# A change to a kernel

A Trainium2 kernel in raw Bass for eight cores. Each change is traced through the code before it is run; then its result is given, and at the end why.

## The inputs

From the reference program:

~~~python
kernel_name = 'mk_seq_preln_d2_jaxref_1024_bb2b7e'
~~~

The reference program's inputs, by name, type and shape, before any split over the cores:

~~~text
L0_attn_x: float32 [8, 2048, 1024]
L0_attn_Wz: float32 [1024, 1024]
L0_attn_bz: float32 [1024]
L0_attn_Wh: float32 [1024, 1024]
L0_attn_bh: float32 [1024]
L0_attn_gamma: float32 [1024]
L0_attn_beta: float32 [1024]
L0_ffn_W_fc: float32 [4096, 1024]
L0_ffn_b_fc: float32 [4096]
L0_ffn_A_fc: float32 [16, 1024]
L0_ffn_B_fc: float32 [4096, 16]
L0_ffn_W_proj: float32 [1024, 4096]
L0_ffn_b_proj: float32 [1024]
L0_ffn_A_proj: float32 [16, 4096]
L0_ffn_B_proj: float32 [1024, 16]
L1_attn_time_decay: float32 [1024]
L1_attn_time_first: float32 [1024]
L1_attn_time_mix_k: float32 [1, 1, 1024]
L1_attn_time_mix_v: float32 [1, 1, 1024]
L1_attn_time_mix_r: float32 [1, 1, 1024]
L1_attn_Wk: float32 [1024, 1024]
L1_attn_Wv: float32 [1024, 1024]
L1_attn_Wr: float32 [1024, 1024]
L1_attn_Wo: float32 [1024, 1024]
L1_ffn_weight: float32 [1024, 1024]
L1_ffn_aux_weight1: float32 [1024, 1024]
L1_ffn_aux_weight2: float32 [1024, 1024]
L1_ffn_bias: float32 [1024]
~~~

## The kernel

This version passes the check below. Parts that the changes do not touch are left out, as marked.

~~~python
import numpy as np
import concourse.bass as bass
import concourse.mybir as mybir
from concourse.bass_utils import run_bass_kernel_spmd
F32 = mybir.dt.float32
BF16 = mybir.dt.bfloat16
AF = mybir.ActivationFunctionType
OP = mybir.AluOpType
AX = mybir.AxisListType
P = 128
D = 1024
KT = 8
N = 512
NT = 4
T = N * NT
LN_EPS = 1e-5
MAGIC = 12582912.0
R_LOW = 40.0
KB = 1024
STEPS = 14
LNEXP = "natural_log_exp_and_others"
SIGM = "sigmoid_and_others"
GELU = "gelu_and_others"
NO = (0,) * STEPS
HALF = (slice(0, 4), slice(4, 8))
LN1_AT = {0: {0: range(0, 4), 1: range(4, 8)}, 1: {3: range(0, 4), 4: range(4, 8)}, 2: {5: range(0, 4), 6: range(4, 8)}}
ROW1_AT = {0: 2, 1: 5, 2: 7}
NORM1_AT = {0: {3: (0,), 4: (1,), 5: (2,), 6: (3,)}, 1: {6: (0,), 7: (1,), 8: (2,), 9: (3,)}, 2: {8: (0, 1), 9: (2,), 10: (3,)}}
# ... lines 29 to 40 stand in the diff
    if r < 16:
        return "fc", hf, 16 * hf + r, 8 * hf + r // 4
    return "pr", hf, r - 16, 8 * hf + 4 + (r - 16) // 2
def plan():
    quant, ff, n, i, step = {}, {}, 0, 0, 0
    while n < 64 or i < 48:
        t, s = divmod(step, STEPS) if step < NT * STEPS else (NT, step - NT * STEPS)
        q = QUANT.get(t, NO)[s] if t < NT else POST_Q
        f = FFCAP.get(t, NO)[s] if t < NT else POST_F
        before = i
        quant[t, s], ff[t, s] = [], []
        while q and n < 64 and (n < 12 or before > max(k for k in range(48) if group(k)[3] == n // 4 - 3)):
            quant[t, s].append(n)
            n, q = n + 1, q - 1
        have = n if t == NT else n - len(quant[t, s])
        while f and i < 48 and 4 * group(i)[3] + 3 < have:
            ff[t, s].append(i)
            i, f = i + 1, f - 1
        step += 1
    return quant, ff, max(s for t, s in ff if t == NT) + 1
def max_of(c):
    w, r = divmod(c, 32)
# ... lines 63 to 69 stand in the diff
    def __init__(self, nc, name, by, known):
        self.sem = nc.alloc_semaphore(name)
        self.by = by
        self.known = known
        self.count = {}
        self.total = 0
    def mark(self, *key):
        self.total += self.by
        self.count[key] = self.total
        return self.sem
    def at(self, *key):
        return self.sem, (self.known[key] if self.known is not None else self.by)
    def end(self):
        return self.sem, (max(self.known.values()) if self.known is not None else self.by)
class Gate:
    def __init__(self, e):
        self.e = e
        self.met = {}
    def wait_ge(self, sem, val):
        if self.met.get(sem.name, 0) < val:
            self.e.wait_ge(sem, val)
            self.met[sem.name] = val
class Ring:
    def __init__(self, banks):
        self.free = [(b, None) for b in banks]
        self.bank = {}
    def take(self, *key):
        b, before = self.free.pop(0)
        self.bank[key] = b
        return b, before
    def give(self, *key):
        self.free.append((self.bank[key], key))
def program(nc, known):
    def din(name, shape, dt=F32):
        return nc.dram_tensor(name, shape, dt, kind="ExternalInput").ap()
    def dint(name, shape):
        return nc.dram_tensor(name, shape, BF16, kind="Internal").ap()
# ... lines 107 to 124 left out
    def at(name, off, shape, dt):
        return nc.alloc_sbuf_tensor_at(name, shape, dt, offset=base + off)
# ... lines 127 to 155 left out
    NUM = [at("NUM%d" % i, oQS + 2 * KB * i, [P, N], F32) for i in range(4)]
    DEN = [at("DEN%d" % i, oLO + 2 * KB * i, [P, N], F32) for i in range(4)]
# ... lines 158 to 183 left out
    tw, vw, sw, gw, yw = Gate(te), Gate(ve), Gate(se), Gate(ge), Gate(sy)
    XIN = {(t, h): ev("xin%d%d" % (t, h), 16) for t in range(NT) for h in range(2)}
# ... lines 186 to 202 left out
    RED, MXALL, QSC = ev("reduced"), ev("max_all"), ev("scale")
# ... lines 204 to 230 left out
    PC, PL, PSC = ev("comp_mm"), ev("lora_mm"), ev("scale_mm")
# ... lines 232 to 234 left out
    L, F = Ring((0, 1, 2, 3)), Ring((6, 7))
    emptied = {"z": GC, "h": G_, "comp": CE, "lora": QW, "scale": QSC, "fc": HMD, "pr": X2,
               "k": EKD, "v": KVM, "r": ERL, "wo": X3, "last": YO, "mean": ROWA, "sq": VAR}
    quant_at, ff_at, post = plan()
    stream = {}
    def xin_ready(t, kk):
        return XIN[t, kk // 4].at()
# ... lines 242 to 244 left out
    def pr_chunk(t, hf, m):
        return 16 * t + 8 * hf + 4 + m // 2
    def ffn_w_used(g):
        t, j = divmod(g, 16)
        hf, i = divmod(j, 8)
        return PFC.at(t, 16 * hf + 4 * i + 3) if i < 4 else PPR.at(t, hf, 2 * (i - 4) + 1)
# ... lines 251 to 253 left out
    def pe():
        sq = [0, 3]
        turn = [None]
        def bank(ring, kind, *key):
            b, before = ring.take(kind, *key)
            if before is not None:
                tw.wait_ge(*emptied[before[0]].at(*before[1:]))
            return ps(b)
        def stat(kind, t, kk, pool_sq=False):
            i = sq[0] % sq[1]
            sq[0] += 1
            if kk == 0:
                tw.wait_ge(*CONST.at())
                if kind in ("l3", "l4"):
                    bank(L, "mean", kind, t)
                    bank(L, "sq", kind, t)
                elif (kind, t) != PAIR_ORDER[0]:
                    bk, bt = PAIR_ORDER[PAIR_ORDER.index((kind, t)) - 1]
                    if bk == "h":
                        tw.wait_ge(*HMUL.at(bt, KT - 1))
                    elif bk == "x":
                        tw.wait_ge(*XH.at(bt, 1))
                    elif bt == 0:
                        tw.wait_ge(*XH.at("ln1", 1))
                    else:
                        tw.wait_ge(*ROWA.at("l", bt))
                        tw.wait_ge(*VAR.at("l", bt))
            bs, bq = stat_banks(kind, t)
            tw.wait_ge(*SQ.at(kind, t, kk))
            if pool_sq:
                tw.wait_ge(*SQG.at(kk))
            te.matmul(bs, ONES[:], SQC[i][:], start=(kk == 0), stop=(kk == KT - 1))
            te.matmul(bq, ONES[:], SQQ[i][:], start=(kk == 0), stop=(kk == KT - 1)).then_inc(PST.mark(kind, t, kk), 1)
            if kind in ("l3", "l4") and kk == KT - 1:
                L.give("mean", kind, t)
                L.give("sq", kind, t)
        def gate(t, m):
            ms = slice(m * P, (m + 1) * P)
            tw.wait_ge(*WZD[m // 4].at())
            b = bank(L, "z", t, m)
            for kk in range(KT):
                if t == 0:
                    tw.wait_ge(*XH.at("ln1", kk // 4))
                else:
                    tw.wait_ge(*XN1.at(t, kk // 2))
                ins = te.matmul(b, WZb[:, kk, ms], XB[t % 2][:, kk, :], start=(kk == 0), stop=(kk == KT - 1))
            ins.then_inc(PZ.mark(t, m), 1)
            tw.wait_ge(*WHD[m // 4].at())
            b = bank(L, "h", t, m)
            for kk in range(KT):
                ins = te.matmul(b, WHb[:, kk, ms], XB[t % 2][:, kk, :], start=(kk == 0), stop=(kk == KT - 1))
            ins.then_inc(PH.mark(t, m), 1)
            L.give("z", t, m)
            L.give("h", t, m)
        def comp(i):
            r, h = (i % 16) // 2, i % 2
            hs = slice(h * N, (h + 1) * N)
            if i < 16:
                tw.wait_ge(*A1D.at())
                tw.wait_ge(*A2D.at())
                lw, rw = A1b, A2b
            else:
                tw.wait_ge(*W1D.at())
                tw.wait_ge(*CE.at(14 + h))
                lw, rw = W1b, PPb
            b = bank(F, "comp", i)
            for kk in range(KT):
                ins = te.matmul(b, lw[:, kk, r * P:(r + 1) * P], rw[:, kk, hs], start=(kk == 0), stop=(kk == KT - 1))
            ins.then_inc(PC.mark(i), 1)
            F.give("comp", i)
        def scale(w):
            tw.wait_ge(*MXC.at(w))
            b = bank(L, "scale", w)
            te.matmul(b[:, 0:1], ONE1[:], MX[0:1, 33:34], start=True, stop=True).then_inc(PSC.mark(w), 1)
            L.give("scale", w)
        def lora(n):
            j, u = divmod(n, 4)
            hf, i = divmod(j, 8)
            if i < 4:
                c = 4 * hf + i
                tw.wait_ge(*LSC.at("fc"))
                rows = slice(32 * (c // 2), 32 * (c // 2) + 16)
                b0 = D + (c % 2) * N
                for h in range(2):
                    a0 = (2 * u + h) * P
                    b = bank(F, "lora", n, h)
                    te.matmul(b, LOR[rows, a0:a0 + P], LOR[rows, b0:b0 + N], start=True, stop=True).then_inc(PL.mark(n, h), 1)
                    F.give("lora", n, h)
            else:
                tw.wait_ge(*LSC.at("pr"))
                b0 = 3 * D + (i - 4) * 256
                for h in range(2):
                    b = bank(F, "lora", n, h)
                    for e in range(2):
                        fb = 16 * hf + 4 * u + 2 * h + e
                        rows = slice(32 * (fb // 8), 32 * (fb // 8) + 16)
                        a0 = 2 * D + (fb % 8) * P
                        ins = te.matmul(b[:, 256 * e:256 * e + 256], LOR[rows, a0:a0 + P], LOR[rows, b0:b0 + 256],
                                        start=True, stop=True)
                    ins.then_inc(PL.mark(n, h), 1)
                    F.give("lora", n, h)
# ... lines 355 to 357 left out
        def fc(t, f):
            g = fc_chunk(t, f)
            w = ffn_w(g)[:].rearrange("p (k c) -> p k c", k=KT)
            fs = slice((f % 4) * P, (f % 4) * P + P)
            tw.wait_ge(*(XH.at(0, 1) if t == 0 else XFD.at(t)))
            ring = L if t == 0 else F
            b = bank(ring, "fc", t, f)
            for kk in range(KT):
                ins = te.matmul(b, w[:, kk, fs], XF[:, kk, :], start=(kk == 0), stop=(kk == KT - 1))
            ins.then_inc(PFC.mark(t, f), 1)
            ring.give("fc", t, f)
            if f % 4 == 3:
                give_back(g)
            if f == 31 and t + 1 < NT:
                stream[turn[0]].append(("xf", t + 1))
        def pr(t, hf, m):
            g = pr_chunk(t, hf, m)
            w = ffn_w(g)[:].rearrange("p (k c) -> p k c", k=16)
            os_ = slice((m % 2) * P, (m % 2) * P + P)
            ring = L if t == 0 else F
            b = bank(ring, "pr", t, hf, m)
            for kk in range(16):
                tw.wait_ge(*HMD.at(t, 16 * hf + kk))
                ins = te.matmul(b, w[:, kk, os_], HM[:, kk, :], start=(kk == 0), stop=(kk == 15))
            ins.then_inc(PPR.mark(t, hf, m), 1)
            ring.give("pr", t, hf, m)
            if m % 2 == 1:
                give_back(g)
        def give_back(g):
            if 16 <= g + 3 < 16 * NT:
                stream[turn[0]].append(("fp", g + 3))
# ... lines 389 to 391 left out
        def l1_give(n):
            if 10 <= n + 3 < 12 * NT:
                stream[turn[0]].append(("l1", n + 3))
        def kvr(v, m):
# ... lines 396 to 398 left out
            for j, (done, kind) in enumerate(((PK, "k"), (PV, "v"), (PR_, "r"))):
                b = bank(L, kind, v, m)
                for kk in range(KT):
                    ins = te.matmul(b, w[:, kk, j * P:(j + 1) * P], XM[j][:, kk, :], start=(kk == 0), stop=(kk == KT - 1))
                ins.then_inc(done.mark(v, m), 1)
            for kind in "krv":
                L.give(kind, v, m)
            l1_give(n)
        def wo(v, m):
            n = 12 * v + 8 + m // 4
            w = l1_w(n)[:].rearrange("p (k c) -> p k c", k=KT)
            b = bank(L, "wo", v, m)
            for kk in range(KT):
                tw.wait_ge(*RW.at(v, kk))
                ins = te.matmul(b, w[:, kk, (m % 4) * P:(m % 4) * P + P], RWb[:, kk, :], start=(kk == 0), stop=(kk == KT - 1))
            ins.then_inc(PWO.mark(v, m), 1)
            L.give("wo", v, m)
            if m % 4 == 3:
                l1_give(n)
        def last(v, m):
            n = 12 * v + 10 + m // 4
            w = l1_w(n)[:].rearrange("p (k c) -> p k c", k=KT)
            b = bank(L, "last", v, m)
            for kk in range(KT):
                tw.wait_ge(*X4.at(v, kk // 4))
                ins = te.matmul(b, w[:, kk, (m % 4) * P:(m % 4) * P + P], RWb[:, kk, :], start=(kk == 0), stop=(kk == KT - 1))
            ins.then_inc(PLA.mark(v, m), 1)
            L.give("last", v, m)
            if m % 4 == 3:
                l1_give(n)
        for kk in range(KT):
            stat("l", 0, kk, kk % 2 == 0)
        gate(0, 0)
        ncomp, nfill, ended = 0, 0, []
        for t in range(NT + 1):
            for s in range(STEPS if t < NT else post):
                turn[0] = (t, s)
                stream[t, s] = []
# ... lines 437 to 456 stand in the diff
                    L.free.append((4, None))
# ... lines 458 to 472 stand in the diff
                        fc(0, num)
                    else:
# ... lines 475 to 480 stand in the diff
            stream[t] = []
            def fcs(a, b):
                for f in range(a, b):
                    if t < NT:
                        fc(t, f)
            def prs(hf, a, b):
                for m in range(a, b):
                    if t < NT:
                        pr(t, hf, m)
                        if hf == 1 and m >= 2:
                            stat("l3", t, m - 2)
            fcs(0, 2)
            stat("l3", v, 6)
            stat("l3", v, 7)
            fcs(2, 16)
            prs(0, 0, 4)
            for m in range(0, KT, 2):
                kvr(v, m)
                kvr(v, m + 1)
                prs(0, 4 + m // 2, 5 + m // 2)
            fcs(16, 20)
            for m in range(KT):
                wo(v, m)
                if m >= 2:
                    stat("l4", v, m - 2)
            fcs(20, 21)
            stat("l4", v, 6)
            stat("l4", v, 7)
# ... lines 509 to 512 left out
    def bank_of(kind, *key):
        ring = F if kind in ("comp", "lora") or kind in ("fc", "pr") and key[0] > 0 else L
        return ps(ring.bank[(kind,) + key])
    def stat_banks(kind, t):
        if kind in ("l3", "l4"):
            return bank_of("mean", kind, t), bank_of("sq", kind, t)
        return ps(4), ps(5)
    def dve():
# ... lines 521 to 552 left out
        def h_sub(t):
            bs, _ = stat_banks("h", t)
# ... lines 555 to 557 left out
        def h_scale(t):
            _, bq = stat_banks("h", t)
# ... lines 560 to 569 left out
        def norm1(n, j):
            js = slice(2 * j, 2 * j + 2)
            vw.wait_ge(*ROW.at("l", n))
            vw.wait_ge(*XIN[n, j // 2].at())
# ... lines 574 to 584 left out
        def x1_sub(t):
            bs, _ = stat_banks("x", t)
# ... lines 587 to 590 left out
        def x1_scale(t):
            _, bq = stat_banks("x", t)
# ... lines 593 to 598 left out
        def reduce(c):
            vw.wait_ge(*MBD[c % 4].at(c))
            vw.wait_ge(*CONST.at())
            col = c % 32
            if c == 32:
                vw.wait_ge(*MXALL.at("fc"))
            ve.tensor_reduce(MX[:, col:col + 1], MB[c % 4][:], AX.X, OP.max, apply_absolute_value=True).then_inc(RED.mark(c), 1)
            if col == 31:
                vw.wait_ge(*RED.at(c))
                if c == 63:
                    vw.wait_ge(*MXC.at("fc"))
                ve.tensor_reduce(MX[:, 32:33], MX[:, 0:32], AX.X, OP.max).then_inc(MXALL.mark("fc" if c == 31 else "pr"), 1)
        def scale_end(w):
            o = 0 if w == "fc" else 4
            b = bank_of("scale", w)
            vw.wait_ge(*PSC.at(w))
            ve.tensor_scalar(QS[:, o:o + 1], b[:, 0:1], 1.0 / 127.0, None, OP.mult).then_inc(QSC.mark(w), 1)
            vw.wait_ge(*QSC.at(w))
            ve.reciprocal(QS[:, o + 1:o + 2], QS[:, o:o + 1]).then_inc(QSC.mark(w, "inv"), 1)
            vw.wait_ge(*QSC.at(w, "inv"))
            ve.tensor_scalar(QS[:, o + 2:o + 3], QS[:, o + 1:o + 2], 2.0, None, OP.mult).then_inc(QSC.mark(w, "inv2"), 1)
        def quant(n):
            j, u = divmod(n, 4)
            w = "fc" if j % 8 < 4 else "pr"
            o = 0 if w == "fc" else 4
            b = quant_buf(n)
            q = QB[b]
            vw.wait_ge(*QBD[b].at(n))
            vw.wait_ge(*QSC.at(w, "inv2"))
# ... lines 628 to 634 stand in the diff
                    vw.wait_ge(*QDO[j % 3].at(j - 3))
            for h in range(2):
                vw.wait_ge(*PL.at(n, h))
                ve.scalar_tensor_tensor(FP[j % 3][:, u * D + h * N:u * D + (h + 1) * N], q[:, h * N:(h + 1) * N], MAGIC,
                                        bank_of("lora", n, h), OP.subtract, OP.add).then_inc(QW.mark(n, h), 1)
        def pr_add(t, hf, m):
            vw.wait_ge(*PPR.at(t, hf, m))
            if hf == 0:
                vw.wait_ge(*XB_.at(t, m))
            else:
                vw.wait_ge(*X2.at(t, 0, m))
            ve.scalar_tensor_tensor(X[t][:, m, :], bank_of("pr", t, hf, m), QS[:, 4:5], X[t][:, m, :],
                                    OP.mult, OP.add).then_inc(X2.mark(t, hf, m), 1)
        def mix(v, ks):
            mu, rs = MU[0], RS[0]
            vw.wait_ge(*ROW.at("l3", v))
            if v == 0:
                vw.wait_ge(*PH.at(3, KT - 1))
                vw.wait_ge(*XH.at(3, 1))
                vw.wait_ge(*XNO[0].at(2))
            else:
                vw.wait_ge(*PR_.at(v - 1, KT - 1))
            for kk in ks:
                i = kk % 2
                xn, dx = XN[i], DX[i]
                if (v, kk) >= (0, 2):
                    vw.wait_ge(*MIX.at(*((v, kk - 2) if kk >= 2 else (v - 1, kk + 6)), 2))
# ... lines 662 to 684 left out
        def wkv(v, m):
            i, n4 = m % 2, m % 4
            bv = bank_of("v", v, m)
            num, den = NUM[n4], DEN[n4]
# ... lines 689 to 692 left out
            elif v > 0:
# ... lines 694 to 697 left out
            ve.tensor_mul(num[:], EK[i][:], bv).then_inc(KVM.mark(v, m), 1)
# ... lines 699 to 712 left out
            ve.tensor_tensor_scan(ALF[:, 1:N + 1], ew, num[:], ALF[:, 0:1], OP.mult, OP.add).then_inc(SCA.mark(v, m), 1)
            ve.tensor_tensor_scan(BET[:, 1:N + 1], ew, EK[i][:], BET[:, 0:1], OP.mult, OP.add).then_inc(SCB.mark(v, m), 1)
            vw.wait_ge(*SCA.at(v, m))
            ve.scalar_tensor_tensor(num[:], num[:], eu, ALF[:, 0:N], OP.mult, OP.add).then_inc(N1.mark(v, m), 1)
# ... lines 717 to 729 left out
        def ln4_norm(v):
# ... lines 731 to 735 left out
            for hf, hs in enumerate(HALF):
                ve.tensor_sub(HX[hf][:], X[v][:, hs, :], bc(mu[:], 4)).then_inc(L4S.mark(v, hf), 1)
            vw.wait_ge(*ROW.at("l4", v))
            for hf, hs in enumerate(HALF):
                vw.wait_ge(*L4S.at(v, hf))
                ve.tensor_mul(RWb[:, hs, :], HX[hf][:], bc(rs[:], 4)).then_inc(X4.mark(v, hf), 1)
# ... lines 742 to 747 left out
        vw.wait_ge(*XIN[0, 0].at())
        vw.wait_ge(*XIN[0, 1].at())
# ... lines 750 to 757 left out
        nfill, ended, scaled = 0, [], []
        for t in range(NT + 1):
            for s in range(STEPS if t < NT else post):
                quants = list(quant_at[t, s])
                fills = range(nfill, nfill + (FILL.get(t, NO)[s] if t < NT else 0))
                nfill += len(fills)
# ... lines 764 to 768 left out
                if ROW1_AT.get(t) == s:
# ... lines 770 to 776 left out
                for j in NORM1_AT.get(t, {}).get(s, ()):
                    norm1(t + 1, j)
                if scaled:
                    scale_end(scaled.pop())
                scaled, ended = ended, []
                for c in fills:
                    reduce(c)
                    if c % 32 == 31:
                        ended.append("fc" if c == 31 else "pr")
                for n in quants:
# ... lines 787 to 793 left out
                for i in ff_at[t, s]:
                    kind, hf, num, _ = group(i)
                    if kind == "pr":
                        pr_add(0, hf, num)
        for t in range(1, NT + 1):
            v = t - 1
            def pr_adds(hf, a, b):
                for m in range(a, b):
                    if t < NT:
                        pr_add(t, hf, m)
            var_rows("l3", v)
# ... lines 805 to 822 left out
    def act():
# ... lines 824 to 831 left out
        def stat(kind, t, kk, src, pool_sq=False):
            i = sq[0] % sq[1]
            sq[0] += 1
            if slots[i] is not None:
                sw.wait_ge(*PST.at(*slots[i]))
            slots[i] = (kind, t, kk)
            if pool_sq:
                se.activation(SQC[i][:], src, AF.Copy).then_inc(SQ.mark(kind, t, kk), 1)
            else:
                se.activation(SQC[i][:], src, AF.Copy).then_inc(SQ.mark(kind, t, kk, "copy"), 1)
                se.activation(SQQ[i][:], src, AF.Square).then_inc(SQ.mark(kind, t, kk), 1)
        def row_a(kind, t):
# ... lines 844 to 850 left out
            else:
# ... lines 852 to 854 left out
                elif kind == "l3" and t == 0:
                    sw.wait_ge(*QW.at(63, 1))
                elif kind == "l3":
                    sw.wait_ge(*MIX.at(t - 1, KT - 1, 2))
                elif kind == "l4" and t == 0:
                    sw.wait_ge(*VAR.at(*sqt[0]))
                    sw.wait_ge(*PST.at("x", 3, KT - 1))
                elif kind == "l4":
# ... lines 863 to 885 left out
        def comp(i):
            r, h = (i % 16) // 2, i % 2
            dst = PPb if i < 16 else WCe
            sw.wait_ge(*PC.at(i))
            if i >= 16:
                sw.wait_ge(*PC.at(15))
            se.activation(dst[:, r, h * N:(h + 1) * N], bank_of("comp", i), AF.Copy).then_inc(CE.mark(i), 1)
        def lora_scale(w):
            c0 = D if w == "fc" else 3 * D
            sw.wait_ge(*LORD.at())
            sw.wait_ge(*QSC.at(w, "inv2"))
            o = 0 if w == "fc" else 4
            se.activation(LOR[:, c0:c0 + D], LOR[:, c0:c0 + D], AF.Copy, scale=QS[:, o + 2:o + 3]).then_inc(LSC.mark(w), 1)
        def add_b(t):
            sw.wait_ge(*XSUB.at(t, 1))
            for k in range(KT):
                se.activation(X[t][:, k, :], X[t][:, k, :], AF.Identity, bias=SM[:, 32 + k:33 + k]).then_inc(XB_.mark(t, k), 1)
        def gelu(t, f):
            act_set(GELU)
            sw.wait_ge(*PFC.at(t, f))
            sw.wait_ge(*QSC.at("fc", "inv2"))
            if f >= 16:
                sw.wait_ge(*PPR.at(t, 0, KT - 1))
            elif t > 0:
                sw.wait_ge(*PPR.at(t - 1, 1, KT - 1))
            else:
                sw.wait_ge(*PC.at(31))
            se.activation(HM[:, f % 16, :], bank_of("fc", t, f), AF.Gelu, bias=SM[:, 88 + f:89 + f],
                          scale=QS[:, 0:1]).then_inc(HMD.mark(t, f), 1)
        def stat_x2(t, kk):
            sw.wait_ge(*X2.at(t, 1, kk))
            stat("l3", t, kk, X[t][:, kk, :])
        sw.wait_ge(*SMD.at())
        act_set(LNEXP)
        se.activation(DR[:, 16:24], SM[:, 56:64], AF.Exp).then_inc(DR2.mark("eu"), 1)
        se.activation(DR[:, 24:32], SM[:, 48:56], AF.Exp).then_inc(DR2.mark("ed"), 1)
        sw.wait_ge(*DR2.at("ed"))
        se.activation(DR[:, 24:32], DR[:, 24:32], AF.Exp, scale=-1.0).then_inc(DR2.mark(), 1)
        for kk in range(KT):
            sw.wait_ge(*xin_ready(0, kk))
            stat("l", 0, kk, X[0][:, kk, :], kk % 2 == 0)
        row_a("l", 0)
        row_b("l", 0)
        gate(0, 0)
        ncomp = 0
        for t in range(NT + 1):
            for s in range(STEPS if t < NT else post):
                if t == NT and s == 0:
                    sq[:] = [0, 2]
                if t < NT and s < 7:
                    gate(t, s + 1)
                if t < NT and s == 8:
                    sw.wait_ge(*SC.at(t, 7))
                    stat("h", t, 7, H[:, 7, :])
                    row_a("h", t)
                    row_b("h", t)
                if t < NT and s == 10:
                    for kk in range(KT):
                        sw.wait_ge(*X1.at(t, kk))
                        stat("x", t, kk, X[t][:, kk, :])
                    row_a("x", t)
                if t < NT and s == 11:
                    row_b("x", t)
                if t + 1 < NT and s == 12:
                    gate(t + 1, 0)
                for kk in LN1_AT.get(t, {}).get(s, ()):
                    sw.wait_ge(*xin_ready(t + 1, kk))
                    stat("l", t + 1, kk, X[t + 1][:, kk, :])
                if ROW1_AT.get(t) == s + 1:
                    row_a("l", t + 1)
                if ROW1_AT.get(t) == s:
                    row_b("l", t + 1)
                if t < NT:
                    for kk in HS_AT[t].get(s, ()):
                        sw.wait_ge(*SC.at(t, kk))
                        stat("h", t, kk, H[:, kk, :])
                if t < NT and s == 13:
                    add_b(t)
                for _ in range(COMP.get(t, NO)[s] if t < NT else 0):
                    comp(ncomp)
                    ncomp += 1
                for n in quant_at[t, s]:
                    if n in (0, 16):
                        lora_scale("fc" if n == 0 else "pr")
                for i in ff_at[t, s]:
                    kind, hf, num, _ = group(i)
                    if kind == "fc":
                        gelu(0, num)
                    elif hf == 1 and num >= 2:
                        stat_x2(0, num - 2)
        def kvr(v, m):
            i = m % 2
            nmx, nmo = CAR[:, 16 + m:17 + m], CAR[:, 24 + m:25 + m]
            act_set(LNEXP)
            sw.wait_ge(*KMX.at(v, m))
            if (v, m) >= (0, 2):
                sw.wait_ge(*D1.at(*((v, m - 2) if m >= 2 else (v - 1, m + 6))))
            elif v == 0:
                sw.wait_ge(*SC.at(3, KT - 1))
            se.activation(EK[i][:], bank_of("k", v, m), AF.Exp, bias=nmx).then_inc(EKD.mark(v, m), 1)
            if v > 0:
                se.activation(CAR[:, 40 + m:41 + m], nmo, AF.Exp, scale=-1.0, bias=nmx).then_inc(CF.mark(v, m), 1)
            sw.wait_ge(*PR_.at(v, m))
            if (v, m) >= (0, 2):
                sw.wait_ge(*D2.at(*((v, m - 2) if m >= 2 else (v - 1, m + 6))))
            se.activation(ER[i][:], bank_of("r", v, m), AF.Relu, bias=SM[:, 122:123]).then_inc(ERL.mark(v, m), 1)
            sw.wait_ge(*ERL.at(v, m))
            se.activation(ER[i][:], ER[i][:], AF.Exp, scale=-1.0, bias=SM[:, 122:123]).then_inc(ERD.mark(v, m), 1)
        def recip(v, m):
            den = DEN[m % 4]
            sw.wait_ge(*D2.at(v, m))
            se.activation(den[:], den[:], AF.Ln).then_inc(DLN.mark(v, m), 1)
            sw.wait_ge(*DLN.at(v, m))
            se.activation(den[:], den[:], AF.Exp, scale=-1.0).then_inc(DRC.mark(v, m), 1)
        for t in range(1, NT + 1):
            v = t - 1
            def gelus(a, b):
                for f in range(a, b):
                    if t < NT:
                        gelu(t, f)
            stat_x2(v, 6)
            stat_x2(v, 7)
            row_a("l3", v)
            row_b("l3", v)
            gelus(0, 16)
            for m in range(KT):
                kvr(v, m)
                if m >= 1:
                    recip(v, m - 1)
            recip(v, KT - 1)
            gelus(16, 20)
            for kk in range(KT):
                sw.wait_ge(*X3.at(v, kk))
                stat("l4", v, kk, X[v][:, kk, :])
            row_a("l4", v)
            row_b("l4", v)
            gelus(20, 32)
            act_set(GELU)
            for m in range(KT):
                b = bank_of("last", v, m)
                sw.wait_ge(*PLA.at(v, m))
                se.activation(b, b, AF.Tanh, bias=SM[:, 40 + m:41 + m]).then_inc(TNH.mark(v, m), 1)
            if t < NT:
                for kk in range(6):
                    stat_x2(t, kk)
    def pool():
        def cast(e, out, in_):
            ge.dma_start(out=out, in_=in_, max_dma_last_dim=8192).then_inc(e.mark(), 16)
        def max_one(w):
            gw.wait_ge(*MXALL.at(w))
# ... lines 1036 to 1041 stand in the diff
            cast(WHD[h], WHb[:, :, hs], WH[:, :, hs])
        for kk in range(0, KT, 2):
            i = kk % 3
            if kk >= 3:
                gw.wait_ge(*PST.at("l", 0, kk - 3))
            gw.wait_ge(*xin_ready(0, kk))
            ge.tensor_mul(SQQ[i][:], X[0][:, kk, :], X[0][:, kk, :]).then_inc(SQG.mark(kk), 1)
        for j in range(4):
            js = slice(2 * j, 2 * j + 2)
            gw.wait_ge(*XH.at("ln1", j // 2))
            ge.tensor_add(X[0][:, js, :], X[0][:, js, :], XB[0][:, js, :]).then_inc(YS0.mark(j), 1)
# ... lines 1053 to 1059 stand in the diff
                    cast(LORD, LOR[:], LORI)
                for _ in range(COMP.get(t, NO)[s]):
                    ncomp += 1
                    if ncomp == 16:
                        gw.wait_ge(*PC.at(15))
                        cast(W1D, W1b[:], W1T)
                for _ in range(FILL.get(t, NO)[s]):
                    nfill += 1
                    if nfill in (32, 64):
                        max_one("fc" if nfill == 32 else "pr")
        def l1_cast(n):
            if n >= 3:
                gw.wait_ge(*l1_w_used(n - 3))
            else:
                gw.wait_ge(*PH.at(3, KT - 1))
            out, src = (LW[n % 3][:, 0:3 * D], KVR[n]) if n < 8 else (LW[n % 3][:], WO[n - 8])
            ge.dma_start(out=out, in_=src, max_dma_last_dim=8192).then_inc(LWC[n % 3].mark(n), 16)
        for n in range(3):
            l1_cast(n)
        for v in range(NT):
            for m in range(KT):
                if v == 0 and m < 7:
                    l1_cast(m + 3)
                if (v, m) == (0, 7):
                    cast(KVRC, KVRD, KVR)
                    cast(WOC, WOD, WO)
                gw.wait_ge(*DRC.at(v, m))
                gw.wait_ge(*N1.at(v, m))
                if v > 0:
                    gw.wait_ge(*PLA.at(v - 1, KT - 1))
                else:
                    gw.wait_ge(*XNO[1].at(3))
                ge.tensor_mul(RWb[:, m, :], NUM[m % 4][:], DEN[m % 4][:]).then_inc(RW.mark(v, m), 1)
            for h in range(2):
                gw.wait_ge(*YO.at(v, 4 * h + 3))
                ge.dma_start(out=YT[:, v, 4 * h:4 * h + 4, :], in_=X[v][:, 4 * h:4 * h + 4, :]).then_inc(YOUT[v, h].mark(), 16)
    def sp():
        def x_half(t, h):
            sy.dma_start(out=X[t][:, 4 * h:4 * h + 4, :], in_=XT[:, t, 4 * h:4 * h + 4, :]).then_inc(XIN[t, h].mark(), 16)
        def max_load(c):
            j, u = max_of(c)
            if c >= 4:
                yw.wait_ge(*RED.at(c - 4))
            sy.dma_start(out=MB[c % 4][:], in_=WQ[j, :, u * D:(u + 1) * D]).then_inc(MBD[c % 4].mark(c), 16)
        def quant_load(n):
            j, u = divmod(n, 4)
            b = quant_buf(n)
            before = [p for p in range(n) if quant_buf(p) == b]
            if before:
                yw.wait_ge(*QW.at(before[-1], 1))
            elif b < 2:
                yw.wait_ge(*PC.at(31))
            else:
                yw.wait_ge(*XN1.at(3, 3))
            sy.dma_start(out=QB[b][:], in_=WQ[j, :, u * D:(u + 1) * D]).then_inc(QBD[b].mark(n), 16)
        def quant_store(j):
            yw.wait_ge(*QW.at(4 * j + 3, 1))
            sy.dma_start(out=QD[j], in_=FP[j % 3][:]).then_inc(QDO[j % 3].mark(j), 16)
        def x2n_store(t):
            yw.wait_ge(*XH.at(t, 1))
            sy.dma_start(out=XND[t], in_=XB[t % 2][:]).then_inc(XNO[t % 2].mark(t), 16)
        def x2n_load(t):
            yw.wait_ge(*PFC.at(t - 1, 31))
            yw.wait_ge(*XNO[t % 2].at(t))
            sy.dma_start(out=XF[:], in_=XND[t]).then_inc(XFD.mark(t), 16)
        def ffn_load(g):
            yw.wait_ge(*ffn_w_used(g - 3))
            if g - 3 < 16:
                yw.wait_ge(*QDO[g % 3].at(g - 3))
            if g < 32:
                yw.wait_ge(*QDO[(g - 16) % 3].at(g - 16))
            sy.dma_start(out=FP[g % 3][:], in_=QD[g % 16]).then_inc(FPD[g % 3].mark(g), 16)
        def l1_load(n):
            v, i = divmod(n, 12)
            yw.wait_ge(*l1_w_used(n - 3))
            out, src = LW[n % 3], (KVRD[i] if i < 8 else WOD[i - 8] if i < 10 else WCD[i - 10].rearrange("p k c -> p (k c)"))
            yw.wait_ge(*(KVRC.at() if i < 8 else WOC.at() if i < 10 else WCO.at(1)))
            sy.dma_start(out=out[:, 0:3 * D if i < 8 else 4 * D], in_=src).then_inc(LWD[n % 3].mark(n), 16)
        def stream_loads(step):
            for kind, n in stream[step]:
                if kind == "fp":
                    ffn_load(n)
                elif kind == "l1":
                    l1_load(n)
                else:
                    x2n_load(n)
        x_half(0, 0)
        sy.dma_start(out=SM[:], in_=SMI).then_inc(SMD.mark(), 16)
        x_half(0, 1)
        yw.wait_ge(*WZD[0].at())
        x_half(1, 0)
        x_half(1, 1)
        yw.wait_ge(*WHD[1].at())
        for c in range(4):
            max_load(c)
        nload, ncomp, nquant = 4, 0, 0
        for t in range(NT + 1):
            for s in range(STEPS if t < NT else post):
                for _ in range(FILL.get(t, NO)[s] if t < NT else 0):
# ... lines 1159 to 1168 stand in the diff
                for _ in range(COMP.get(t, NO)[s] if t < NT else 0):
                    ncomp += 1
                    if ncomp == 32:
                        quant_load(0)
                        quant_load(1)
                        nquant = 2
                        yw.wait_ge(*CE.at(31))
                        for h in range(2):
                            sy.dma_start(out=WCD[h], in_=WCe[:, :, h * N:(h + 1) * N]).then_inc(WCO.mark(h), 16)
                if t < NT and t > 0 and s == 12:
                    x2n_store(t)
                for n in quant_at[t, s]:
                    if n % 4 == 3:
                        quant_store(n // 4)
                    ahead = 2 if n + 2 < Q_EARLY + 2 else 4
# ... lines 1184 to 1189 stand in the diff
        for t in range(NT):
            for h in range(2):
                yw.wait_ge(*YOUT[t, h].at())
        for e in (PLA, YO, TNH, RW):
            yw.wait_ge(*e.end())
    pe()
    dve()
    act()
    pool()
    sp()
    return {name: e.count for name, e in evs.items()}
def new_bass():
    return bass.Bass("TRN2", target_bir_lowering=False, dynamic_dma_scratch_size=4096)
def build():
    known = program(new_bass(), None)
    nc = new_bass()
    assert program(nc, known) == known
    return nc
def _prep_shared(inputs):
    f = np.float32
    c = np.ascontiguousarray
    def lhs(w):
        return c(np.asarray(w, f).reshape(KT, P, -1).transpose(1, 0, 2))
    def col(v, n):
        return np.asarray(v, f).reshape(n, P).T
    sm = np.zeros((P, 128), f)
    sm[:, 0:8] = col(inputs["L0_attn_bz"], 8)
# ... lines 1217 to 1260 left out
def kernel(**inputs):
# ... lines 1262 to 1265 left out
    for b in range(8):
        xt = x[b].T.reshape(KT, P, NT, N).transpose(1, 2, 0, 3)
        in_maps.append(dict(XT=np.ascontiguousarray(xt), **shared))
    res = run_bass_kernel_spmd(nc, in_maps, core_ids=list(range(8)))
    out = []
    for r in res.results:
        y = np.asarray(r["YT"], np.float32)
        out.append(y.transpose(2, 0, 1, 3).reshape(D, T).T)
    return np.stack(out, axis=0)
~~~

## The check

Each version is built for the chip and then run in the instruction-level simulator with its race detector on. The run must end, and the outputs must be finite and agree with the reference within bounds. A version can fail by a data race, a semaphore race, a deadlock, NaN or inf, wrong values, a read of memory that it has not written, or a refusal by the build. The simulator fills memory that was never written with NaN and refuses most reads of bytes that still belong to an earlier tile. The race detector takes semaphore waits and drains, with what follows from them, as order. Queue order serves between TensorE's matmuls and transposes, except in the row-tile case below; on another engine it does not order a compute instruction's write after an earlier compute instruction's read, whatever the distance. It also counts as data races, when nothing orders them, two engines on one PSUM bank and 32-partition quadrant, reads included; two matmuls from different row tiles of one tiling mode into one bank and quadrant; and two Pool instructions in which different Q7 cores both read or both write the same 16 partitions, the cores being counted from each operand's start partition. A wait on an engine's compute instruction covers its earlier compute instructions. Most reads of SBUF or PSUM bytes last written under another tensor's name are refused, padding included.

## Change 1, to the kernel above

~~~diff
--- before.py
+++ after.py
@@ -29,12 +29,12 @@
 HS_LATE = {6: range(0, 4), 7: range(4, 7)}
 HS_SOON = {3: range(0, 2), 4: range(2, 4), 5: range(4, 5), 6: range(5, 6), 7: range(6, 7)}
 HS_AT = {0: HS_SOON, 1: HS_LATE, 2: {7: range(0, 7)}, 3: HS_SOON}
-COMP = {1: (4, 4, 4, 4, 0, 0, 0, 0, 4, 4, 4, 4, 0, 0)}
+COMP = {0: (0, 0, 0, 0, 0, 0, 0, 0, 2, 3, 3, 2, 3, 3), 1: (0, 0, 3, 3, 3, 3, 2, 2, 0, 0, 0, 0, 0, 0)}
 FILL = {0: (1, 1, 1, 2, 2, 2, 2, 2, 3, 2, 2, 2, 1, 1), 1: (3, 3, 3, 2, 2, 2, 3, 2, 3, 2, 2, 3, 2, 2),
         2: (2, 2, 2, 0, 0, 0, 0, 0, 0, 0, 0, 0, 0, 0)}
-QUANT = {1: (0, 0, 0, 0, 0, 0, 0, 0, 0, 0, 0, 0, 2, 2), 2: (1, 1, 1, 2, 2, 2, 2, 2, 2, 2, 2, 2, 2, 2),
-         3: (2, 2, 2, 2, 2, 2, 2, 2, 2, 2, 2, 2, 2, 2)}
-FFCAP = {2: (2,) * STEPS, 3: (2,) * STEPS}
+QUANT = {1: (0, 0, 0, 0, 0, 0, 0, 0, 1, 1, 1, 1, 2, 2), 2: (1, 1, 1, 2, 2, 2, 2, 2, 2, 2, 2, 2, 2, 2),
+         3: (2, 2, 2, 2, 2, 2, 2, 2, 3, 2, 3, 2, 3, 2)}
+FFCAP = {1: (0,) * 12 + (2, 2), 2: (1,) * 8 + (3,) * 6, 3: (1,) * 8 + (3,) * 6}
 POST_Q, POST_F = 2, 3
 def group(i):
     hf, r = divmod(i, 24)
@@ -63,7 +63,7 @@
     return (r // 16) * 8 + 4 * w + (r % 16) // 4, r % 4
 def quant_buf(n):
     return n % 2 if n < Q_EARLY else (n - Q_EARLY) % 4
-Q_EARLY = 24
+Q_EARLY = 28
 PAIR_ORDER = [("l", 0), ("l", 1), ("h", 0), ("x", 0), ("l", 2), ("h", 1), ("x", 1), ("l", 3), ("h", 2), ("x", 2),
               ("h", 3), ("x", 3)]
 class Ev:
@@ -437,20 +437,14 @@
                 quants = list(quant_at[t, s])
                 if quants:
                     lora(quants.pop(0))
+                if t < NT and s == 8:
+                    stat("h", t, 7)
                 if t < NT and s < 7:
                     gate(t, s + 1)
-                if t < NT and s == 8:
-                    stat("h", t, 7)
-                if t < NT and s == 10:
-                    for kk in range(KT):
-                        stat("x", t, kk)
                 if t + 1 < NT and s == 11:
                     gate(t + 1, 0)
-                for kk in LN1_AT.get(t, {}).get(s, ()):
-                    stat("l", t + 1, kk)
-                if t < NT:
-                    for kk in HS_AT[t].get(s, ()):
-                        stat("h", t, kk)
+                if quants and t < NT and s < 8:
+                    lora(quants.pop(0))
                 if t == NT and s == 0:
                     sq[:] = [0, 2]
                     tw.wait_ge(*XH.at(3, 1))
@@ -458,15 +452,6 @@
                     F.free.append((5, None))
                 if ended:
                     scale(ended.pop())
-                for _ in range(COMP.get(t, NO)[s] if t < NT else 0):
-                    comp(ncomp)
-                    ncomp += 1
-                for _ in range(FILL.get(t, NO)[s] if t < NT else 0):
-                    nfill += 1
-                    if nfill in (32, 64):
-                        ended.append("fc" if nfill == 32 else "pr")
-                for n in quants:
-                    lora(n)
                 for i in ff_at[t, s]:
                     kind, hf, num, _ = group(i)
                     if kind == "fc":
@@ -475,6 +460,23 @@
                         pr(0, hf, num)
                         if hf == 1 and num >= 2:
                             stat("l3", 0, num - 2)
+                if t < NT and s == 10:
+                    for kk in range(KT):
+                        stat("x", t, kk)
+                for kk in LN1_AT.get(t, {}).get(s, ()):
+                    stat("l", t + 1, kk)
+                if t < NT:
+                    for kk in HS_AT[t].get(s, ()):
+                        stat("h", t, kk)
+                for n in quants:
+                    lora(n)
+                for _ in range(COMP.get(t, NO)[s] if t < NT else 0):
+                    comp(ncomp)
+                    ncomp += 1
+                for _ in range(FILL.get(t, NO)[s] if t < NT else 0):
+                    nfill += 1
+                    if nfill in (32, 64):
+                        ended.append("fc" if nfill == 32 else "pr")
         for t in range(1, NT + 1):
             v = t - 1
             turn[0] = t
@@ -628,7 +630,9 @@
             ve.tensor_scalar(q[:], q[:], QS[:, o + 1:o + 2], MAGIC, OP.mult, OP.add).then_inc(QR.mark(n), 1)
             vw.wait_ge(*QR.at(n))
             if u == 0:
-                if j < 3:
+                if j == 0:
+                    vw.wait_ge(*PC.at(31))
+                elif j < 3:
                     vw.wait_ge(*WCO.at(1))
                 else:
                     vw.wait_ge(*ffn_w_used(j - 3))
@@ -1036,6 +1040,7 @@
             if w == "pr":
                 gw.wait_ge(*PSC.at("fc"))
             ge.tensor_reduce(MX[0:1, 33:34], MX[:, 32:33], AX.C, OP.max).then_inc(MXC.mark(w), 1)
+        gw.wait_ge(*XIN[0, 1].at())
         for h in range(2):
             hs = slice(h * N, (h + 1) * N)
             cast(WZD[h], WZb[:, :, hs], WZ[:, :, hs])
@@ -1053,7 +1058,7 @@
         nfill, ncomp = 0, 0
         for t in range(NT):
             for s in range(STEPS):
-                if (t, s) == (0, 5):
+                if (t, s) == (0, 2):
                     gw.wait_ge(*RED.at(nfill - 1))
                     cast(A1D, A1b[:], A1T)
                     cast(A2D, A2b[:], A2I)
@@ -1159,10 +1164,6 @@
                     if nload < 64:
                         max_load(nload)
                         nload += 1
-                        if nload == 64:
-                            yw.wait_ge(*RED.at(63))
-                            x_half(3, 0)
-                            x_half(3, 1)
                 if (t, s) == (0, 12):
                     x_half(2, 0)
                     x_half(2, 1)
@@ -1184,6 +1185,10 @@
                     while nquant < 64 and nquant <= n + ahead:
                         quant_load(nquant)
                         nquant += 1
+                if (t, s) == (2, 2):
+                    yw.wait_ge(*RED.at(63))
+                    x_half(3, 0)
+                    x_half(3, 1)
                 stream_loads((t, s))
         for t in range(1, NT + 1):
             stream_loads(t)
~~~

### Trace

1. The diff, in order.
   - COMP moves to t=0 steps 8–13 and t=1 steps 2–7. QUANT starts at (1,8), with some threes at t=3. FFCAP starts at (1,12), with threes late.
   - Q_EARLY goes from 24 to 28, which moves the QB slots.
   - PE step body: stat("h",t,7) comes before the gate, a second early lora is added under `t < NT and s < 8`, and the `ff_at` loop now runs before the x, l and h stats, the remaining loras, comp and fill counting.
   - DVE quant: for j=0 the wait WCO(1) becomes PC(31), before the FP[0] write.
   - Pool waits for XIN[0,1] before the WZ casts, and the A1/A2 casts move from (0,5) to (0,2).
   - SP: x_half(3,·) moves from the 64th max load to the end of (2,2).

2. COMP counts. t=0 gives 2+3+3+2+3+3=16 and t=1 gives 3·4+2·2=16, so 32 in all. Pool's `if ncomp == 16` lands at (0,13), waits PC(15) and casts W1. PE's comp(16) at (1,2) waits W1D. SP's `if ncomp == 32` lands at (1,7), before the first quant at (1,8). Every index keeps its producer.

3. Can F (banks 6,7) stall on three comps in a step? The third takes the first's bank and waits CE, which ACT issues in the same step after its stats. PE has issued its own stats before comp, so ACT's PST waits are already fed. No cycle there.

4. x_half(3). FILL sums to 24+34+6=64, ending at (2,2), so RED(63) is issued in DVE's step (2,2). SP's quant loop at (2,2) asks only for QW of earlier units. The first use of X[3] is LN1_AT[2] at steps 5 and 6, through `xin_ready(t + 1, kk)`. Closed by that wait.

5. The Pool gate on XIN[0,1]: SP issues x_half(0,1) unconditionally, before its WZD wait. No cycle. The A1/A2 cast at (0,2) now waits RED(1). Which bytes A1b and A2b share is in left-out lines, so that stays undecided.

6. DVE j=0. `vw.wait_ge(*PC.at(31))` covers all comp reads by PE but no longer the WCD stores from WCe. Does FP[0] overlap WCe? The addresses are left out, so no finding can rest on this.

7. The plan by hand. `ff` needs `4 * group(i)[3] + 3 < have`, and `have` excludes the step's own quants except when t == NT.
   - t=1: n reaches 1,2,3,4,6,8 over s8–s13; i=0,1 at s12 (have 4) and i=2,3 at s13.
   - t=2: n goes 9,10,11,13,15,17,19, then s7 stops at 20 (n=20 needs before>11, and before is 11). Then 22,24,26,28,30,32. i goes 5 to 12 over s0–s7, then 15,18,20,20,22,22.
   - t=3: n goes 34 to 48 over s0–s7 and i goes 23 to 30. s8 adds no quant (n=48 needs before>31); i=33. s9: 50, 36. s10: 53, 39. s11: 55, 42. s12: 58, with i=42 refused since 55<55 fails. s13: 60, 44.
   - Post 0: quants [60,61], have=62, i=44,45. Post 1: quants [62,63], have=64, i=46,47. So post=2.

8. QB slots with Q_EARLY=28. Units 0–27 alternate slots 0 and 1. At n=28, step (2,12), `ahead` becomes 4, and loads 30 and 31 wait XN1(3,3), which norm1 gives at (2,10). Load 32 reuses slot 0 and waits QW(28,1). All precede their consumers.

9. L banks with ff earlier. gate(t+1,0) at s=11 takes two banks that ACT empties at s=12. Three ff in that same step would reach the fifth taker, but (2,11) holds no ff (chunk 6 needs 27<26), and (1,11) has cap 0. At (2,12) two prs take the other two. No stall.

10. ff before the remaining loras, for t<NT. An ff item uses a chunk whose four units belong to earlier steps, because `have` subtracts the current quants. Their loras are already on the TensorE queue, so DVE can finish them. Sound there.

11. The same order for t=NT. There `have = n if t == NT`, so a post step may use units quantised in that very step. In post 0, i=44,45 are pr m=4,5 on chunk 14, units 56–59, all earlier: fine. In post 1, i=46 is hf=1, r=22, m=6, chunk 8+4+3=15, units 60–63. Units 62 and 63 belong to this step.

12. PE in post 1. `lora(quants.pop(0))` issues lora(62). The second early lora, `if quants and t < NT and s < 8`, is skipped because t=NT. The ff loop then calls pr(0,1,6). Only afterwards does `for n in quants: lora(n)` issue lora(63). Previously that loop preceded ff.

13. What does pr(0,1,6) need? It reads FP[15 % 3]=FP[0], viewed as k=16 by 256. Unit u=3 writes columns 3D to 4D, which are k=12..15, so `w[:, kk, os_]` at kk=12..15 reads unit 63's output. That output is written by `ve.scalar_tensor_tensor(FP[j % 3]...)`, marked QW(63,h), after `vw.wait_ge(*PL.at(n, h))`. PL(63,h) comes only from lora(63).

14. ffn_w's body is in left-out lines. For g<16 nothing reloads FP by DMA before t=0 uses it (ffn_load starts at g=16), so the cross-engine read must be ordered by QW(4g+3,1), here QW(63,1); the passing version cannot be race-free without such a wait. The Trainium skill's architecture page says engines run in parallel and synchronize only through semaphores.

15. The cycle: PE stands at the wait for QW(63,1) before pr(0,1,6). DVE stands at PL(63,0) inside quant(63). PL(63,0) needs lora(63), behind PE's wait in PE's own stream. Could PE's reorder window free it? The Trainium skill's TensorE page limits that to pulling LDWEIGHTS ahead, with matmuls in program order. ACT, Pool and SP issue none of these increments. Nothing breaks the cycle.

16. Weighing. The stall in post 1 is certain on every schedule, given the wait of step 14. The FP[0] wait of step 6 and the early A1 cast could only be races through unseen addresses, and the author's j=0 split suggests disjoint bytes. The forecast is a run that stops with PE and DVE waiting on each other near the end of the quantisation.

Verdict before the run: it deadlocks (chance of passing: 4 in 100).

### Result

The version deadlocked.

~~~text
DeadlockException: Deadlock detected!
simulate(): machine quiescent with 5 timeline(s) still parked — deadlock:
  Core 0: PE waits for ACT, ACT waits for PE.
  Core 0: PE is stuck at I-859 (EventSemaphore, just before kernel.py:340): lora_scaled (Sem195) is 0 and must be >= 1. ACT I-8736 (Activation, kernel.py:902) would add 1, but comes 9 instructions after I-8727, where ACT is stuck; 1 more instruction would add to it.
  Core 0: ACT is stuck at I-8727 (EventSemaphore, just before kernel.py:854): stat_mm (Sem209) is 47 and must be >= 48. PE I-866 (Matmult, kernel.py:286) would add 1, but comes 7 instructions after I-859, where PE is stuck; 112 more instructions would add to it.
  Core 0: PL is stuck at I-10121 (EventSemaphore, just before kernel.py:1042): max_all (Sem157) is 1 and must be >= 2. DVE I-6178 (TensorReduce, kernel.py:612) would add 1, but comes 173 instructions after I-6005, where DVE is stuck.
  Core 0: SP is stuck at I-10373 (EventSemaphore, just before kernel.py:1119): quant_w (Sem170) is 0 and must be >= 2. DVE I-6006 (TensorScalarPtr, kernel.py:642) would add 1, but comes 1 instruction after I-6005, where DVE is stuck; 127 more instructions would add to it.
  Core 0: DVE is stuck at I-6005 (EventSemaphore, just before kernel.py:642): lora_mm (Sem213) is 0 and must be >= 1. PE I-861 (Matmult, kernel.py:340) would add 1, but comes 2 instructions after I-859, where PE is stuck; 127 more instructions would add to it.
~~~

## Trying a fix

No step of the trace reached this cycle. By the plan, unit 0 falls in step (1,8). There PE issues `lora(0)` first and waits for `lora_scaled` 1; ACT adds that only at the end of the step, after `row_a("h", 1)`, which needs `stat_mm` 48 (l0, l1, h0, x0, l2, h1: six times eight) from `stat("h", 1, 7)`, behind PE's wait. DVE's `lora_mm`, SP's `quant_w` and Pool's `max_all` follow. The change set it off by moving QUANT to (1,8). The same slip waits at (2,5): the early `lora(16)` precedes stat l3, while ACT's fourth copy waits for the first. The scale must be issued before ACT's stats; moving it there cures both and keeps the new PE order. Steps 11 to 15 found a third cycle in post 1, so unit 63's lora must precede `pr(0, 1, 6)`.

~~~diff
--- before.py
+++ after.py
@@ -453,4 +453,6 @@
                 if ended:
                     scale(ended.pop())
+                while quants and t == NT:
+                    lora(quants.pop(0))
                 for i in ff_at[t, s]:
                     kind, hf, num, _ = group(i)
@@ -939,4 +941,7 @@
                 if t < NT and s < 7:
                     gate(t, s + 1)
+                for n in quant_at[t, s]:
+                    if n in (0, 16):
+                        lora_scale("fc" if n == 0 else "pr")
                 if t < NT and s == 8:
                     sw.wait_ge(*SC.at(t, 7))
@@ -969,7 +974,4 @@
                     comp(ncomp)
                     ncomp += 1
-                for n in quant_at[t, s]:
-                    if n in (0, 16):
-                        lora_scale("fc" if n == 0 else "pr")
                 for i in ff_at[t, s]:
                     kind, hf, num, _ = group(i)
~~~

ACT's scales now wait only for LORD, cast at (0,2), and QSC, which DVE gives at (1,4) and (2,4), before (1,8) and (2,5). They write LOR columns that no issued matmul reads. In the post steps all loras precede the ff work, as in the passing order. No count changes. The remaining risk is a race that the deadlocks hid: the FP[0] wait on PC(31), the early A1 cast, or the moved x_half(3), whose addresses are not printed. Chance of passing: 66 in 100.

The patched version deadlocked.

~~~text
DeadlockException: Deadlock detected!
simulate(): machine quiescent with 5 timeline(s) still parked — deadlock:
  Core 0: DVE waits for PE, PE waits for DVE.
  Core 0: DVE is stuck at I-6123 (EventSemaphore, just before kernel.py:644): lora_mm (Sem213) is 14 and must be >= 15. PE I-975 (Matmult, kernel.py:340) would add 1, but comes 10 instructions after I-965, where PE is stuck; 113 more instructions would add to it.
  Core 0: PE is stuck at I-965 (EventSemaphore, just before kernel.py:366): gate_g (Sem159) is 16 and must be >= 17. DVE I-6129 (TensorScalarPtr, kernel.py:547) would add 1, but comes 6 instructions after I-6123, where DVE is stuck; 15 more instructions would add to it.
[cut]
~~~

### A second try, on top of the first

The run shows the first fault gone: `lora_mm` stands at 14, so units 0 to 6 are through, and a fault it hid shows. The message is cut after PE. `gate_g` 17 is the h bank of `gate(2, 0)`, after eight each for t=0 and t=1. Step (1,11) gives L the z and h banks, (1,12) gives `fc(0, 0)` and `fc(0, 1)`; with four banks, (1,13)'s `fc(0, 3)` takes the h bank. DVE empties it six instructions after its wait for `lora(7)`, unit 7 of the same step, which the change put behind the ff loop. The early second lora covers only s below 8. The repair must put remaining loras before ff work from step 8 on too. Step 10 keeps its order: its x stats should not fall behind loras, and its ff banks were emptied in earlier steps.

~~~diff
--- before.py
+++ after.py
@@ -453,5 +453,5 @@
                 if ended:
                     scale(ended.pop())
-                while quants and t == NT:
+                while quants and s != 10:
                     lora(quants.pop(0))
                 for i in ff_at[t, s]:
~~~

At (1,13) both loras now precede the fc work, so DVE passes quant(7) and empties the h bank. Below step 8 no lora is left over, and the post steps stay as patched. At (2,10) and (3,10) the ff banks date from step 9 or before. Pending loras need only F banks, freed by DVE in unit order. The remaining risk is a later ring stall, or a race through unprinted addresses such as FP[0] and A1b. Chance of passing: 66 in 100.

The patched version passed the check.

The pass bears out both mended orders; the (2,5) and post-1 edits were not tested alone, and the patched version was not run on a chip. It cures the fault but gives up ff work ahead of later loras, except in step 10, which is safe only by this plan. "must put remaining loras before ff work from step 8 on" claims too much: the run shows a stall only at (1,13). The body of `row_a` is left out, so the first try takes its wait for `stat_mm` 48 from the message.

## Why change 1 failed

An engine's queued wait must not depend on work that its feeder places behind a wait for something later on that engine's own queue. The rule comes from the in-order streams. Before the change unit 0 came at (1,12), where ACT needed nothing from PE queued behind `lora(0)`, so the late scale was harmless.

The second fault has a ring's form of the rule: a bank taken again must be emptied by work that does not follow, on the emptying engine, an item fed from behind the taker. DVE finishes a step's quants before the next step's gate; the lines of that gate are left out, but the message shows it behind unit 7. Previously all of a step's loras preceded its ff work, so DVE could always reach that gate.

A chip would hang too, because engines synchronize only through semaphores and matmuls keep program order.

The trace in hindsight. The outcome was forecast rightly from a wrong cause: steps 11 to 15 decided it with lora(63) behind pr(0,1,6) in post 1. Recounted, that order is real in the failing plan. The QW wait in the unprinted `ffn_w` is inferred, so that deadlock is likely, but no run reached it. The patched version empties `quants` before the ff loop there.

Step 16 is false in "certain on every schedule", "PE and DVE waiting on each other" and "near the end of the quantisation": the run stops at unit 0, in (1,8), between PE and ACT. No step compared PE's early lora with ACT's late `lora_scale`.

Step 9's "No stall" is false: it skips (1,13), and DVE, not ACT, empties the h bank. Step 10's "Sound there" fails at the same place: it checked the units that an ff item reads, not the bank it takes. The doubts of steps 5 and 6 led to no fault that the check sees, since the patched version keeps those lines and passes.

To carry over. When work is moved to another place or step, list for that step what each engine issues in order, and check that no wait of one engine is fed by an instruction that another places behind a wait for something the first issues only after its own wait, directly or through further engines. Do this at the first unit of each kind, where one-time scaling happens, and for every ring bank taken again, by naming the engine that empties it and what stands before that on its queue.
